# A change to a kernel

A Trainium2 kernel in raw Bass. Each change is traced through the code before it is run; then its result is given, and at the end why.

## The inputs

From the reference program:

~~~python
kernel_name = 'mk_flamingo_gated_d2_seqx_r8_b441f3'
~~~

The reference program's inputs, by name, type and shape:

~~~text
x: float32 [64, 128, 128]
ctx_1024: float32 [64, 77, 128]
mask_Bx1xSxS2_if1: int32 [64, 1, 128, 77]
mask_BxS2_ff1: float32 [64, 77]
g_xattn: float32 [2]
g_ffn: float32 [2]
L0_xattn_Wv: float32 [128, 128]
L0_xattn_Wk: float32 [128, 128]
L0_xattn_Wq: float32 [128, 128]
L0_xattn_Wo: float32 [128, 128]
L0_xattn_bo: float32 [128]
L0_ffn_router_w: float32 [128, 8]
L0_ffn_up_w: float32 [8, 128, 512]
L0_ffn_down_w: float32 [8, 512, 128]
L1_xattn_Wq: float32 [128, 128]
L1_xattn_bq: float32 [128]
L1_xattn_Wk: float32 [128, 128]
L1_xattn_bk: float32 [128]
L1_xattn_Wv: float32 [128, 128]
L1_xattn_bv: float32 [128]
L1_xattn_Wo: float32 [128, 128]
L1_xattn_bo: float32 [128]
L1_ffn_rw1: float32 [128, 512]
L1_ffn_rb1: float32 [512]
L1_ffn_rw2: float32 [512, 8]
L1_ffn_rb2: float32 [8]
L1_ffn_W1: float32 [8, 128, 512]
L1_ffn_b1: float32 [8, 512]
L1_ffn_W2: float32 [8, 512, 128]
L1_ffn_b2: float32 [8, 128]
~~~

## The kernel

This version passes the check below. Parts that the changes do not touch are left out, as marked.

~~~python
from contextlib import ExitStack
import numpy as np
import concourse.bass as bass
from concourse import mybir
F32 = mybir.dt.float32
F16 = mybir.dt.float16
BF16 = mybir.dt.bfloat16
I32 = mybir.dt.int32
ALU = mybir.AluOpType
ACT = mybir.ActivationFunctionType
AX = mybir.AxisListType.X
B, S, D = 64, 128, 128
K2 = 77
H, HD = 16, 8
G = 4
E, HID = 8, 512
C = HID // 128
TB = 4
# ... lines 19 to 24 stand in the diff
EPS = 1e-5
BQ, BK, BV, BO1, BO0, B2, RB2 = 0, 512, 1024, 1152, 1280, 1408, 1408 + E * D
NBIAS = RB2 + E
C_ID, C_NQ, C_NK, C_SEL, C_UP, C_LOW, C_HALF, C_EPS = 0, 128, 129, 130, 133, 197, 261, 265
NCONST = C_EPS + TB
def wait(eng, sem, value):
    if isinstance(value, int) and value <= 0:
        return
    eng.wait_ge(sem, value)
def loaded(i, p):
    return 8 * (i - p) + 16
def flamingo(nc, x, ctx_in, mask0, mask1, gates_in, consts, wq, wk, wv, wo, biases, rw0, up, down, rw1, rw2, b1, rb1, out):
    with ExitStack() as ctx:
        def sb(name, shape, dt):
            return ctx.enter_context(nc.sbuf_tensor(name, shape, dt))
        def sem(name):
            return ctx.enter_context(nc.semaphore(name))
        made = {}
        def shared_sem(name):
            if name not in made:
                made[name] = sem(name)
            return made[name]
        x_all = sb("x_all", [128, B, D], F32)
        cst = sb("cst", [128, NCONST], F32)
        ident_bf = sb("ident_bf", [128, 128], BF16)
        ones_all = sb("ones_all", [128, 128], BF16)
        ones_bf = ones_all[0:3, :]
        tg = sb("tg", [128, 4], F32)
# ... lines 53 to 56 left out
        bias_bf = sb("bias_bf", [3, NBIAS], BF16)
# ... lines 58 to 64 left out
        rw0_hl = sb("rw0_hl", [128, 2, E], F16)
        rw1_hl = sb("rw1_hl", [128, 2, HID], F16)
        rw2_hl = sb("rw2_hl", [128, 2, C, E], F16)
# ... lines 68 to 73 left out
        xn = sb("xn", [128, 2, D], F32)
# ... lines 75 to 79 left out
        v_s = sb("v_s", [K2, 2, H, 32], F32)
        mx = sb("mx", [128, H], F32)
        sd = sb("sd", [128, 4, G, K2], F32)
        NP, NPT = H * K2, H * 128
        shared = sb("shared", [128, max(NP + NPT, 2 * C * TOK)], F32)
        p_s = shared[:, 0:NP].rearrange("q (j g k) -> q j g k", j=4, g=G)
        pt_s = shared[0:K2, NP:NP + NPT].rearrange("k (j g q) -> k j g q", j=4, g=G)
# ... lines 87 to 93 stand in the diff
        h32 = sb("h32", [128, C, TOK], F32)
        h_hl = shared[:, 0:2 * C * TOK].bitcast(F16).rearrange("p (a t c n) -> p a t c n", a=2, t=2, c=C)
        lg = sb("lg", [128, TB, E], F32)
        cmp_a = sb("cmp_a", [128, TB, E, E], F32)
        cmp_b = sb("cmp_b", [128, TB, E, E], F32)
        rank = sb("rank", [128, TB, E], F32)
        lmax = sb("lmax", [128, TB], F32)
        lsum = sb("lsum", [128, TB], F32)
        gate = sb("gate", [128, B, E], F32)
        ps_s = ctx.enter_context(nc.psum_tensor("ps_s", [128, 4, 512], F32))
        ps_a = ctx.enter_context(nc.psum_tensor("ps_a", [128, 512], F32))
        ps_b = ctx.enter_context(nc.psum_tensor("ps_b", [128, 512], F32))
        ps_6 = ctx.enter_context(nc.psum_tensor("ps_6", [128, 512], F32))
        ps_7 = ctx.enter_context(nc.psum_tensor("ps_7", [128, 512], F32))
        ident = cst[:, C_ID:C_ID + 128]
# ... lines 109 to 112 left out
        progs = {k: [] for k in ("sp", "act", "dve", "pool", "pe")}
        def setup_sp(sp):
            sp.dma_start(cst[:, :], consts).then_inc(m["setup_ld"], 16)
            sp.dma_start(tg[:, :], gates_in.partition_broadcast(128)).then_inc(m["setup_ld"], 16)
# ... lines 117 to 130 left out
        rb1_f = small_w[:, o:o + C]
# ... lines 132 to 149 left out
        def setup_dve(dve):
# ... lines 151 to 157 left out
            nc.vector.tensor_scalar(wq_s[:, :, :, :], wq_s[:, :, :, :], float(INV), None, ALU.mult).then_inc(m["const_ok"], 1)
# ... lines 159 to 180 left out
            sp.wait_ge(m["const_ok"], NCONST_OK)
            for k in range(3):
                sp.dma_start(pen1[k:k + 1, :, :], pen_parts[:, k, :]).then_inc(m["pen_moved"], 16)
        def attention(layer):
            o = layer * B
            n = ("x_ld0", "x_ld1", "ctx_ld0", "ctx_ld1", "mask_ld0", "mask_ld1", "pen", "st1", "st2", "st3", "st4", "xn", "xct", "xct_ev", "q", "q_hi", "q_st",
                 "kv", "v_ev", "k_hi", "k_st", "s", "mx", "sd", "p", "pt0", "pt1", "pt2", "pt3", "pe0", "pe1", "pe2", "pe3",
# ... lines 188 to 195 stand in the diff
                    sp.dma_start(x_all[:, bass.ds(i - o, 1), :], x[bass.ds(i - o, 1), :, :].rearrange("b s d -> s b d")).then_inc(s[f"x_ld{p}"], 16)
                wait(sp, s["xct"], xct_of(i - 2))
                sp.dma_start(ctx_s[:, p, :], ctx_in[bass.ds(i - o, 1), :, :].rearrange("b s d -> s (b d)")).then_inc(s[f"ctx_ld{p}"], 16)
                if layer == 0:
                    wait(sp, s["pen"], i - 1)
                    sp.dma_start(mask_s[:, p, :], mask0[bass.ds(i - o, 1), 0, :, :].rearrange("b s k -> s (b k)")).then_inc(s[f"mask_ld{p}"], 16)
            def sp_prog(sp):
# ... lines 203 to 209 stand in the diff
                    pen_sp(sp)
                with sp.Fori(o + 2, o + B - 1, 2) as i:
                    load(sp, i, 0)
                    load(sp, i + 1, 1)
            def pool_batch(pool, i, p):
                if layer == 0:
                    wait(pool, s[f"mask_ld{p}"], loaded(i, p))
                    wait(pool, s["s"], i - 1)
                wait(pool, s["st2"], i + 1)
                nc.gpsimd.tensor_tensor(rstd[:, p, :], mv[:, p, 1:2], cst[:, C_EPS:C_EPS + 1], ALU.add).then_inc(s["st3"], 1)
                if layer == 0:
# ... lines 221 to 234 stand in the diff
                pe.wait_ge(s[f"ctx_ld{p}"], loaded(i, p))
                nc.tensor.transpose(ps_7[:, 128:256], xn[:, p, :], ident)
                return nc.tensor.transpose(ps_7[:, 256:256 + K2], ctx_s[:, p, :], ident[0:K2, 0:K2])
            def prob_transposes(j, sem_):
                ps = (ps_a, ps_b)[j % 2]
# ... lines 240 to 249 stand in the diff
                        o_ = ps_6[:, g * 128:(g + 1) * 128]
                        mm = nc.tensor.matmul(o_, wq_s[:, layer, g, :], xc_t[:, p, 128:256], start=True, stop=layer == 0)
                        if layer:
                            mm = nc.tensor.matmul(o_, bias_bf[:, BQ + g * 128:BQ + (g + 1) * 128], ones_bf[:, :], start=False, stop=True)
                    mm.then_inc(s["q"], 1)
                if tail:
                    pe.wait_ge(s["pe2"], t + 1)
                    pe.wait_ge(s["pe3"], t + 1)
                    for g in range(G):
                        for j in range(4):
# ... lines 260 to 266 stand in the diff
                        nc.tensor.matmul(o_, wk_s[:, layer, g, :], xc_t[:, p, 256:256 + K2], start=True, stop=layer == 0)
                        if layer:
                            nc.tensor.matmul(o_, bias_bf[:, BK + g * 128:BK + (g + 1) * 128], ones_bf[:, 0:K2], start=False, stop=True)
                    o_ = ps_6[0:K2, G * K2:G * K2 + 128]
                    mm = nc.tensor.matmul(o_, xc_t[:, p, 256:256 + K2], wv_s[:, layer, :], start=True, stop=layer == 0)
                    if layer:
                        mm = nc.tensor.matmul(o_, ones_bf[:, 0:K2], bias_bf[:, BV:BV + 128], start=False, stop=True)
                    mm.then_inc(s["kv"], 1)
                if tail:
                    pe.wait_ge(s["u_ev"], t + 1)
                    wait(pe, s["x_new"], t)
                    for g in range(G):
                        mm = nc.tensor.transpose(ps_7[:, g * 128:(g + 1) * 128], u_s[:, g, :], ident)
                    mm.then_inc(s["ut"], 1)
                if mid:
                    pe.wait_ge(s["p"], k + 1)
# ... lines 283 to 302 stand in the diff
                            nc.tensor.matmul(o_, ident_bf[:, :], pen0[:, p:p + 1, :].broadcast_to([128, G, K2]), start=True, stop=True)
                        else:
                            nc.tensor.matmul(o_, ones_all[:, :], pen1[:, bass.ds(i - o, 1), :].broadcast_to([128, G, K2]), start=True, stop=True)
                    for g in range(G):
                        for j in range(4):
                            r = 32 * j
                            mm = nc.tensor.matmul(ps_s[:, j, g * K2:(g + 1) * K2], q_st[r:r + 32, g, :], k_st[r:r + 32, g, :],
                                                  start=False, stop=True, skip_group_check=True)
                    mm.then_inc(s["s"], 1)
                if tail:
                    pe.wait_ge(s["xct_ev"], xct_of(i + 1))
                    nc.tensor.matmul(ps_7[:, 0:128], xc_t[:, q, 0:128], wo_s[:, layer, :], start=True, stop=False)
                    bo = BO1 if layer else BO0
                    nc.tensor.matmul(ps_7[:, 0:128], ones_bf[:, :], bias_bf[:, bo:bo + 128], start=False, stop=True).then_inc(s["o"], 1)
                if mid:
# ... lines 318 to 333 stand in the diff
                    pe.wait_ge(m["const_ok"], NCONST_OK)
# ... lines 335 to 368 stand in the diff
                    nc.scalar.activation(pt_s[:, j, :, :].rearrange("k g q -> k (g q)"), ps[0:K2, :], ACT.Copy).then_inc(s[f"pe{j}"], 1)
# ... lines 370 to 388 stand in the diff
                if layer == 0:
                    wait(dve, s[f"x_ld{p}"], loaded(i, p))
                wait(dve, s["xn"], i - 1)
                nc.vector.bn_stats(stats[:, p, :], xb).then_inc(s["st1"], 1)
            def norm_aggregate(p):
                nc.vector.bn_aggr(mv[:, p, :], stats[:, p, :]).then_inc(s["st2"], 1)
            def normalise(dve, i, p, n):
                wait(dve, s["st1"], n)
                wait(dve, s["st4"], i + 1)
# ... lines 398 to 420 stand in the diff
                    nc.vector.reciprocal(rden[:, :], ut[:, :, HD]).then_inc(s["rden"], 1)
# ... lines 422 to 453 stand in the diff
            progs["pe"].append(pe_prog)
            progs["act"].append(act_prog)
# ... lines 456 to 592 stand in the diff
        def experts(layer):
            o = layer * NBLK
            n = ("w_ld", "w_hi", "w_lo", "up", "h_ev", "h_hi", "h_lo", "y", "x_new")
            s = {k: shared_sem("f_" + k) for k in n}
            ups = [shared_sem(f"f_up{c}") for c in range(C)]
# ... lines 598 to 607 stand in the diff
            def split_weights(act, dve):
                for k, dst in enumerate((up_hl[:, :, :, :], down_hl[:, :, :, :, :].rearrange("p t e c d -> p t e (c d)"))):
                    if act is not None:
                        act.wait_ge(s["w_ld"], 16 * (2 * layer + k + 1))
                        nc.scalar.activation(dst[:, 0], stage[:, :, :], ACT.Copy).then_inc(s["w_hi"], 1)
                    else:
                        dve.wait_ge(s["w_hi"], 2 * layer + k + 1)
                        nc.vector.tensor_tensor(dst[:, 1], stage[:, :, :], dst[:, 0], ALU.subtract).then_inc(s["w_lo"], 1)
            def pe_prog(pe):
                pe.wait_ge(m["phase_end"], base)
                pe.wait_ge(s["w_lo"], 2 * layer + 2)
                def up_products(i, e, u):
                    for c in range(C):
                        wait(pe, evs[c], u)
                        for k, (a, w) in enumerate(((0, 0), (1, 0), (0, 1))):
                            mm = nc.tensor.matmul(ps_s[:, c, :], up_hl[:, w, e, c * 128:(c + 1) * 128],
                                                  xt_hl[:, a, bass.ds((i - o) * TOK, TOK)], start=k == 0, stop=k == 2)
                        mm.then_inc(ups[c], 1)
                def down_products(e, u):
                    ps = (ps_a, ps_b)[e % 2]
                    pe.wait_ge(los[C - 1], u + 1)
                    wait(pe, s["x_new"], u - 1)
# ... lines 630 to 658 left out
            def act_prog(act):
                act.wait_ge(m["phase_end"], base)
                split_weights(act, None)
                with act.Fori(o, o + NBLK) as i:
                    for e in range(E):
                        u = i * E + e
                        for c in range(C):
                            act.wait_ge(ups[c], u + 1)
                            act.wait_ge(los[c], u)
                            if layer:
                                nc.scalar.activation(h32[:, c, :], ps_s[:, c, :], ACT.Relu, bias=b1_f[:, e, c:c + 1]).then_inc(evs[c], 1)
                            else:
                                nc.scalar.activation(h32[:, c, :], ps_s[:, c, :], ACT.Gelu_apprx_tanh).then_inc(evs[c], 1)
                phase_end(act)
            def pool_prog(pool):
                pool.wait_ge(m["phase_end"], base)
                phase_end(pool)
            def dve_prog(dve):
                dve.wait_ge(m["phase_end"], base)
                split_weights(None, dve)
                def hidden(e, u):
                    for c in range(C):
                        dve.wait_ge(evs[c], u + 1)
                        if c == 0:
                            wait(dve, s["y"], u - 1)
                        nc.vector.tensor_copy(h_hl[:, e % 2, 0, c, :], h32[:, c, :]).then_inc(his[c], 1)
                        dve.wait_ge(his[c], u + 1)
                        nc.vector.tensor_tensor(h_hl[:, e % 2, 1, c, :], h32[:, c, :], h_hl[:, e % 2, 0, c, :], ALU.subtract).then_inc(los[c], 1)
                def residual(i, e, u):
                    ps = (ps_a, ps_b)[e % 2]
                    dve.wait_ge(s["y"], u + 1)
                    wait(dve, s["x_new"], u)
                    for b in range(TB):
                        xb = x_all[:, bass.ds((i - o) * TB + b, 1), :].rearrange("s b d -> s (b d)")
                        gb = gate[:, bass.ds((i - o) * TB + b, 1), e:e + 1].rearrange("s b e -> s (b e)")
                        ins = nc.vector.scalar_tensor_tensor(xb, ps[:, b * 128:(b + 1) * 128], gb, xb, ALU.mult, ALU.add)
                    ins.then_inc(s["x_new"], 1)
                hidden(0, o * E)
                for e in range(E):
                    hidden((e + 1) % 2, o * E + e + 1)
                    residual(o, e, o * E + e)
                with dve.Fori(o + 1, o + NBLK - 1) as i:
                    for e in range(E):
                        hidden((e + 1) % 2, i * E + e + 1)
                        residual(i, e, i * E + e)
                i = o + NBLK - 1
                for e in range(E):
                    if e < E - 1:
                        hidden((e + 1) % 2, i * E + e + 1)
                    residual(i, e, i * E + e)
                phase_end(dve)
            progs["sp"].append(sp_prog)
            progs["pool"].append(pool_prog)
            progs["pe"].append(pe_prog)
            progs["act"].append(act_prog)
# ... lines 714 to 723 stand in the diff
        @block.sync
        def _(sp):
            for f in progs["sp"]:
                f(sp)
            store(sp)
        @block.gpsimd
# ... lines 730 to 756 left out
        both = [stack(a[f"L{l}_xattn_{name}"], G).T.reshape(D, G, 128) for l in range(2)]
# ... lines 758 to 760 left out
    bias = np.concatenate([
        stack(a["L1_xattn_bq"], 0), stack(a["L1_xattn_bk"], 0), a["L1_xattn_bv"], a["L1_xattn_bo"], a["L0_xattn_bo"],
        a["L1_ffn_b2"].reshape(-1), a["L1_ffn_rb2"]])
# ... lines 764 to 792 left out
~~~

## The check

Each version is built for the chip and then run in the instruction-level simulator with its race detector on. The run must end, and the outputs must be finite and agree with the reference within bounds. A version can fail by a data race, a semaphore race, a deadlock, NaN or inf, wrong values, a read of memory that it has not written, or a refusal by the build. The simulator fills memory that was never written with NaN and refuses most reads of bytes that still belong to an earlier tile.

## Change 1, to the kernel above

~~~diff
--- before.py
+++ after.py
@@ -19,6 +19,7 @@
 NBLK = B // TB
 TOK = TB * S
 TOPK = (4, 2)
+FREE = 320
 INV = 1.0 / np.sqrt(np.float32(HD))
 PEN0 = float(-1e20 * INV)
 FMIN = float(np.finfo(np.float32).min)
@@ -87,7 +88,8 @@
         u_s = sb("u_s", [128, G, 128], F32)
         rden = sb("rden", [128, H], F32)
         an = sb("an", [128, H, HD], F32)
-        xn4 = sb("xn4", [128, 2, TB, D], F32)
+        xn4 = sb("xn4", [128, TB, D], F32)
+        hr_hl = sb("hr_hl", [128, 2, C, 128], F16)
         wide = sb("wide", [128, B * S], F32)
         xt_hl = wide[:, :].bitcast(F16).rearrange("p (a n) -> p a n", a=2)
         bias_f = wide[0:3, 0:3 * NBIAS].rearrange("p (a n) -> p a n", a=3)
@@ -188,8 +190,27 @@
                  "u", "u_ev", "ut", "rden", "an", "o", "x_new")
             s = {k: shared_sem("a_" + k) for k in n}
             neg_q, neg_k = cst[:, C_NQ:C_NQ + 1], cst[:, C_NK:C_NK + 1]
+            CHAIN = 3 if layer else 1
+            rn = ("st", "st2", "st3", "st4", "xn", "xt", "hi", "lo", "hid", "h_ev", "h_hi", "h_lo", "l", "lg", "lmax", "sub", "exp",
+                  "cmp", "cmq", "cms", "rank", "sel", "prod", "sum", "rec", "gate")
+            z = {k: shared_sem("r_" + k) for k in rn}
+            OR = layer * NBLK
             def xct_of(i):
                 return i + 1 + 3 * layer
+            def on(i):
+                return not isinstance(i, int) or o <= i < o + B
+            def block_on(r):
+                return not isinstance(r, int) or OR <= r < OR + NBLK
+            def steps(eng, f):
+                for r in (0, 1):
+                    for b in range(TB):
+                        f(eng, OR + r, b)
+                with eng.Fori(OR + 2, OR + NBLK - 1) as r:
+                    for b in range(TB):
+                        f(eng, r, b)
+                for r in (NBLK - 1, NBLK, NBLK + 1):
+                    for b in range(TB):
+                        f(eng, OR + r, b)
             def load(sp, i, p):
                 if layer == 0:
                     wait(sp, s["st1"], i - 1)
@@ -203,7 +224,7 @@
                 if layer == 0:
                     setup_sp(sp)
                 else:
-                    sp.wait_ge(m["phase_end"], 3 * 4)
+                    sp.wait_ge(m["phase_end"], 2 * 4)
                 load(sp, o, 0)
                 load(sp, o + 1, 1)
                 if layer == 0:
@@ -221,14 +242,22 @@
                     nc.gpsimd.tensor_scalar(pen0[:, p, :], mask_s[:, p, :], 0, PEN0, ALU.is_equal, ALU.mult).then_inc(s["pen"], 1)
                 wait(pool, s["st3"], i + 1)
                 nc.gpsimd.tensor_tensor(rstd[:, p, :], rstd[:, p, :], cst[:, C_HALF:C_HALF + 1], ALU.pow).then_inc(s["st4"], 1)
+            def pool_step(pool, r, b):
+                i = r * TB + b
+                if b == 2 and block_on(r - 1):
+                    R = r - 1
+                    pool.wait_ge(z["st2"], R + 1)
+                    nc.gpsimd.tensor_tensor(rs4[:, :, 0], mv4[:, :, 1], cst[:, C_EPS:C_EPS + TB], ALU.add).then_inc(z["st3"], 1)
+                    pool.wait_ge(z["st3"], R + 1)
+                    nc.gpsimd.tensor_tensor(rs4[:, :, 0], rs4[:, :, 0], cst[:, C_HALF:C_HALF + TB], ALU.pow).then_inc(z["st4"], 1)
+                if on(i + 2):
+                    pool_batch(pool, i + 2, b % 2)
             def pool_prog(pool):
                 if layer == 0:
                     setup_pool(pool)
                 pool_batch(pool, o, 0)
                 pool_batch(pool, o + 1, 1)
-                with pool.Fori(o + 2, o + B - 1, 2) as i:
-                    pool_batch(pool, i, 0)
-                    pool_batch(pool, i + 1, 1)
+                steps(pool, pool_step)
                 phase_end(pool)
             def next_transposes(pe, i, p):
                 pe.wait_ge(s["xn"], i + 1)
@@ -240,10 +269,44 @@
                 for g in range(G):
                     mm = nc.tensor.transpose(ps[0:K2, g * 128:(g + 1) * 128], p_s[:, j, g, :], ident)
                 mm.then_inc(sem_, 1)
-            def front(pe, i, p, mid, tail):
+            def token_transposes(pe, R):
+                pe.wait_ge(z["xn"], R + 1)
+                if layer:
+                    wait(pe, z["h_ev"], R * TB - o)
+                for b in range(TB):
+                    mm = nc.tensor.transpose(ps_s[:, b, FREE:FREE + 128], xn4[:, b, :], ident)
+                mm.then_inc(z["xt"], 1)
+            def router_hidden(pe, R, b):
+                if b == 0:
+                    pe.wait_ge(z["hi"], R + 1)
+                    pe.wait_ge(z["lo"], R + 1)
+                else:
+                    pe.wait_ge(z["h_ev"], R * TB - o + b)
+                for c in range(C):
+                    for k, (a, w) in enumerate(((0, 0), (1, 0), (0, 1))):
+                        mm = nc.tensor.matmul(ps_s[:, c, FREE:FREE + 128], rw1_hl[:, w, c * 128:(c + 1) * 128],
+                                              xt_hl[:, a, bass.ds((R - OR) * TOK + b * 128, 128)], start=k == 0, stop=k == 2)
+                mm.then_inc(z["hid"], 1)
+            def router_logits(pe, R, b):
+                o_ = ps_s[:, 0, FREE + 128 + b * E:FREE + 128 + (b + 1) * E]
+                if layer == 0:
+                    for k, (a, w) in enumerate(((0, 0), (0, 1), (1, 0))):
+                        mm = nc.tensor.matmul(o_, xt_hl[:, a, bass.ds((R - OR) * TOK + b * 128, 128)], rw0_hl[:, w, :],
+                                              start=k == 0, stop=k == 2)
+                else:
+                    pe.wait_ge(z["h_lo"], R * TB - o + b + 1)
+                    nc.tensor.matmul(o_, ones_bf[:, :], bias_bf[:, RB2:RB2 + E], start=True, stop=False)
+                    for c in range(C):
+                        for k, (a, w) in enumerate(((0, 0), (0, 1), (1, 0))):
+                            mm = nc.tensor.matmul(o_, hr_hl[:, a, c, :], rw2_hl[:, w, c, :], start=False, stop=c == C - 1 and k == 2)
+                mm.then_inc(z["l"], 1)
+            def pe_step(pe, r, b):
+                i = r * TB + b
+                p = b % 2
                 q = 1 - p
                 k, t = i - 1, i - 2
-                if front_on(i):
+                mid, tail = on(k), on(t)
+                if on(i):
                     pe.wait_ge(s["xct_ev"], xct_of(i))
                     wait(pe, s["k_st"], i)
                     for g in range(G):
@@ -260,7 +323,13 @@
                             mm = nc.tensor.matmul(ps_a[32 * j:32 * j + 32, g * 128:(g + 1) * 128], v_s[:, p, 4 * g + j, :],
                                                   pt_s[:, j, g, :], start=True, stop=True)
                     mm.then_inc(s["u"], 1)
-                if front_on(i):
+                if b == 3 and block_on(r - 1):
+                    wait(pe, s["sd"], min(i, o + B) if isinstance(i, int) else i)
+                    token_transposes(pe, r - 1)
+                if layer and b < 3 and block_on(r - 2):
+                    wait(pe, s["sd"], min(i, o + B) if isinstance(i, int) else i)
+                    router_hidden(pe, r - 2, b + 1)
+                if on(i):
                     pe.wait_ge(s["q_st"], i + 1)
                     for g in range(G):
                         o_ = ps_6[:, g * K2:(g + 1) * K2]
@@ -283,20 +352,38 @@
                     prob_transposes(0, s["pt0"])
                     wait(pe, s["pe3"], k)
                     prob_transposes(1, s["pt1"])
+                if layer and block_on(r - 2):
+                    if b < 3:
+                        pe.wait_ge(z["h_ev"], (r - 2) * TB - o + b + 2)
+                    router_logits(pe, r - 2, b)
+                if layer and b == 3 and block_on(r - 1):
+                    router_hidden(pe, r - 1, 0)
+                if not layer and b == 0 and block_on(r - 2):
+                    pe.wait_ge(z["hi"], r - 1)
+                    pe.wait_ge(z["lo"], r - 1)
+                    for b_ in range(TB):
+                        router_logits(pe, r - 2, b_)
                 if tail:
                     pe.wait_ge(s["an"], t + 1)
                     mm = nc.tensor.transpose(ps_7[:, 0:128], an[:, :, :].rearrange("q h d -> q (h d)"), ident)
-                if front_on(i + 1):
+                if on(i + 1):
                     if not tail:
                         pe.wait_ge(s["xct_ev"], xct_of(i))
                     mm = next_transposes(pe, i + 1, q)
-                if tail or front_on(i + 1):
+                if tail or on(i + 1):
                     mm.then_inc(s["xct"], 1)
-                if front_on(i):
+                if on(i):
                     pe.wait_ge(s["k_st"], i + 1)
                     if layer == 0:
                         pe.wait_ge(s["pen"], i + 1)
                     wait(pe, s["sd"], i)
+                    if b == CHAIN and block_on(r - 2):
+                        pe.wait_ge(z["lg"], r - 1)
+                    if b == 3 and block_on(r - 1):
+                        if layer:
+                            pe.wait_ge(z["h_ev"], (r - 1) * TB - o + 1)
+                        else:
+                            pe.wait_ge(z["lo"], r)
                     for j in range(4):
                         o_ = ps_s[:, j, 0:G * K2].rearrange("q (g k) -> q g k", g=G)
                         if layer == 0:
@@ -318,16 +405,6 @@
                     for j in (2, 3):
                         pe.wait_ge(s[f"pe{j - 2}"], k + 1)
                         prob_transposes(j, s[f"pt{j}"])
-            def front_on(i):
-                return not isinstance(i, int) or i < o + B
-            def steps(eng, f):
-                for i in range(4):
-                    f(eng, o + i, i % 2, i > 0, i > 1)
-                with eng.Fori(o + 4, o + B - 3, 2) as i:
-                    f(eng, i, 0, True, True)
-                    f(eng, i + 1, 1, True, True)
-                for i in range(B - 2, B + 2):
-                    f(eng, o + i, i % 2, i < B + 1, True)
             def pe_prog(pe):
                 if layer == 0:
                     pe.wait_ge(m["setup_ld"], NLD)
@@ -335,34 +412,49 @@
                     pe.wait_ge(m["bias_ok"], BIAS_STEPS)
                 else:
                     pe.wait_ge(m["pen_moved"], 48)
-                    pe.wait_ge(m["phase_end"], 3 * 4)
+                    pe.wait_ge(m["phase_end"], 2 * 4)
                 next_transposes(pe, o, 0).then_inc(s["xct"], 1)
-                steps(pe, front)
+                steps(pe, pe_step)
                 phase_end(pe)
             def evacuate_transposes(act, i, p, first, last):
                 act.wait_ge(s["xct"], xct_of(i))
                 nc.scalar.activation(xc_t[:, p, first:last], ps_7[:, first:last], ACT.Copy).then_inc(s["xct_ev"], 1)
-            def act_batch(act, i, p, mid, tail):
+            def router_relu(act, R, b):
+                act.wait_ge(z["hid"], R * TB - o + b + 1)
+                wait(act, z["h_lo"], R * TB - o + b)
+                for c in range(C):
+                    ins = nc.scalar.activation(h32[:, c, 0:128], ps_s[:, c, FREE:FREE + 128], ACT.Relu, bias=rb1_f[:, c:c + 1])
+                ins.then_inc(z["h_ev"], 1)
+            def act_step(act, r, b):
+                i = r * TB + b
+                p = b % 2
                 q = 1 - p
                 k, t = i - 1, i - 2
-                if front_on(i):
+                mid, tail = on(k), on(t)
+                if on(i):
                     act.wait_ge(s["q"], i + 1)
                     wait(act, s["q_st"], i)
                     nc.scalar.activation(q_hi[:, :, :].rearrange("p g q -> p (g q)"), ps_6[:, :], ACT.Copy).then_inc(s["q_hi"], 1)
                 if tail:
                     act.wait_ge(s["u"], t + 1)
                     nc.scalar.activation(u_s[:, :, :].rearrange("p g q -> p (g q)"), ps_a[:, :], ACT.Copy).then_inc(s["u_ev"], 1)
+                if b == 3 and block_on(r - 1):
+                    act.wait_ge(z["xt"], r)
+                    nc.scalar.activation(xt_hl[:, 0, bass.ds((r - 1 - OR) * TOK, TOK)].rearrange("d (b s) -> d b s", b=TB),
+                                         ps_s[:, :, FREE:FREE + 128], ACT.Copy).then_inc(z["hi"], 1)
                 if mid:
                     act.wait_ge(s["sd"], k + 1)
                     wait(act, s["pt3"], k)
                     nc.scalar.activation(p_s[:, :, :, :].rearrange("q j g k -> q (j g k)"), sd[:, :, :, :].rearrange("q j g k -> q (j g k)"),
                                          ACT.Exp).then_inc(s["p"], 1)
-                if front_on(i):
+                if on(i):
                     act.wait_ge(s["kv"], i + 1)
                     nc.scalar.activation(v_s[:, p, :, 0:HD], ps_6[0:K2, G * K2:G * K2 + 128].rearrange("k (h d) -> k h d", h=H),
                                          ACT.Copy).then_inc(s["v_ev"], 1)
                     wait(act, s["k_st"], i)
                     nc.scalar.activation(k_hi[:, :, :].rearrange("p g k -> p (g k)"), ps_6[:, 0:G * K2], ACT.Copy).then_inc(s["k_hi"], 1)
+                if layer and b < 3 and block_on(r - 2):
+                    router_relu(act, r - 2, b + 1)
                 def evacuate(j):
                     act.wait_ge(s[f"pt{j}"], k + 1)
                     ps = (ps_a, ps_b)[j % 2]
@@ -370,19 +462,25 @@
                 if mid:
                     evacuate(0)
                     evacuate(1)
-                if tail or front_on(i + 1):
-                    evacuate_transposes(act, i + 1, q, 0 if tail else 128, 256 + K2 if front_on(i + 1) else 128)
+                if tail or on(i + 1):
+                    evacuate_transposes(act, i + 1, q, 0 if tail else 128, 256 + K2 if on(i + 1) else 128)
+                if layer and b == 3 and block_on(r - 1):
+                    router_relu(act, r - 1, 0)
                 if mid:
                     evacuate(2)
+                if b == CHAIN and block_on(r - 2):
+                    act.wait_ge(z["sub"], r - 1)
+                    nc.scalar.activation(lg[:, :, :], lg[:, :, :], ACT.Exp).then_inc(z["exp"], 1)
+                if mid:
                     evacuate(3)
             def act_prog(act):
                 if layer == 0:
                     setup_act(act)
                     act.wait_ge(m["const_ok"], NCONST_OK)
                 else:
-                    act.wait_ge(m["phase_end"], 3 * 4)
+                    act.wait_ge(m["phase_end"], 2 * 4)
                 evacuate_transposes(act, o, 0, 128, 256 + K2)
-                steps(act, act_batch)
+                steps(act, act_step)
                 phase_end(act)
             def norm_stats(dve, i, p):
                 xb = x_all[:, bass.ds(i - o, 1), :].rearrange("s b d -> s (b d)")
@@ -398,23 +496,86 @@
                 wait(dve, s["xct"], xct_of(i - 2))
                 nc.vector.tensor_scalar(xn[:, p, :], x_all[:, bass.ds(i - o, 1), :].rearrange("s b d -> s (b d)"), mv[:, p, 0:1], rstd[:, p, :],
                                         ALU.subtract, ALU.mult).then_inc(s["xn"], 1)
-            def dve_batch(dve, i, p, mid, tail):
+            def router_pick(dve, R):
+                dve.wait_ge(z["l"], (R - OR) * 4 + 4 + 4 * OR)
+                nc.vector.tensor_copy(lg[:, :, :].rearrange("p b e -> p (b e)"), ps_s[:, 0, FREE + 128:FREE + 128 + TB * E]).then_inc(z["lg"], 1)
+                dve.wait_ge(z["lg"], R + 1)
+                mine = lg[:, :, :].unsqueeze(3).broadcast_to([128, TB, E, E])
+                other = lg[:, :, :].unsqueeze(2).broadcast_to([128, TB, E, E])
+                for b in range(TB):
+                    nc.vector.tensor_tensor(cmp_a[:, b], other[:, b], mine[:, b], ALU.is_gt)
+                    ins = nc.vector.tensor_tensor(cmp_b[:, b], other[:, b], mine[:, b], ALU.is_equal)
+                ins.then_inc(z["cmp"], 1)
+                nc.vector.tensor_reduce(lmax[:, :], lg[:, :, :], AX, ALU.max).then_inc(z["lmax"], 1)
+                dve.wait_ge(z["lmax"], R + 1)
+                nc.vector.tensor_tensor(lg[:, :, :], lg[:, :, :], lmax[:, :].unsqueeze(2).broadcast_to([128, TB, E]), ALU.subtract).then_inc(z["sub"], 1)
+                dve.wait_ge(z["cmp"], R + 1)
+                low = cst[:, C_LOW:C_LOW + 64].rearrange("p (a b) -> p a b", a=E)
+                for b in range(TB):
+                    ins = nc.vector.tensor_tensor(cmp_b[:, b], cmp_b[:, b], low, ALU.mult)
+                ins.then_inc(z["cmq"], 1)
+                dve.wait_ge(z["cmq"], R + 1)
+                nc.vector.tensor_tensor(cmp_a[:, :, :, :], cmp_a[:, :, :, :], cmp_b[:, :, :, :], ALU.add).then_inc(z["cms"], 1)
+                dve.wait_ge(z["cms"], R + 1)
+                nc.vector.tensor_reduce(rank[:, :, :], cmp_a[:, :, :, :], AX, ALU.add).then_inc(z["rank"], 1)
+                dve.wait_ge(z["rank"], R + 1)
+                nc.vector.tensor_scalar(rank[:, :, :], rank[:, :, :], float(TOPK[layer]), None, ALU.is_lt).then_inc(z["sel"], 1)
+            def router_gates(dve, R):
+                dve.wait_ge(z["sel"], R + 1)
+                dve.wait_ge(z["exp"], R + 1)
+                nc.vector.tensor_tensor(lg[:, :, :], lg[:, :, :], rank[:, :, :], ALU.mult).then_inc(z["prod"], 1)
+                dve.wait_ge(z["prod"], R + 1)
+                nc.vector.tensor_reduce(lsum[:, :], lg[:, :, :], AX, ALU.add).then_inc(z["sum"], 1)
+                dve.wait_ge(z["sum"], R + 1)
+                nc.vector.reciprocal(lsum[:, :], lsum[:, :]).then_inc(z["rec"], 1)
+                dve.wait_ge(z["rec"], R + 1)
+                nc.vector.scalar_tensor_tensor(gate[:, bass.ds((R - OR) * TB, TB), :], lg[:, :, :], tg[:, 2 + layer:3 + layer],
+                                               lsum[:, :].unsqueeze(2).broadcast_to([128, TB, E]), ALU.mult, ALU.mult).then_inc(z["gate"], 1)
+            def router_split(dve, R, b):
+                dve.wait_ge(z["h_ev"], R * TB - o + b + 1)
+                wait(dve, z["l"], R * TB + b)
+                nc.vector.tensor_copy(hr_hl[:, 0], h32[:, :, 0:128]).then_inc(z["h_hi"], 1)
+                dve.wait_ge(z["h_hi"], R * TB - o + b + 1)
+                nc.vector.tensor_tensor(hr_hl[:, 1], h32[:, :, 0:128], hr_hl[:, 0], ALU.subtract).then_inc(z["h_lo"], 1)
+            def token_rows(R, b):
+                return x_all[:, bass.ds((R - OR) * TB + b, 1), :].rearrange("s b d -> s (b d)")
+            def dve_step(dve, r, b):
+                i = r * TB + b
+                p = b % 2
                 q = 1 - p
                 t = i - 2
-                if front_on(i):
+                tail = on(t)
+                if on(i):
                     dve.wait_ge(s["q_hi"], i + 1)
                     nc.vector.scalar_tensor_tensor(q_st[:, :, :].rearrange("p g q -> p (g q)"), q_hi[:, :, :].rearrange("p g q -> p (g q)"), neg_q,
                                                    ps_6[:, :], ALU.mult, ALU.add).then_inc(s["q_st"], 1)
-                if front_on(i + 2):
+                if b == 2 and block_on(r - 1):
+                    dve.wait_ge(s["x_new"], t)
+                    for b_ in range(TB):
+                        ins = nc.vector.bn_stats(st4[:, b_, :], token_rows(r - 1, b_))
+                    ins.then_inc(z["st"], 1)
+                if on(i + 2):
                     norm_stats(dve, i + 2, p)
-                if front_on(i + 1):
-                    normalise(dve, i + 1, q, i + 3 if front_on(i + 2) else 0)
-                if front_on(i + 2):
+                if on(i + 1):
+                    normalise(dve, i + 1, q, i + 3 if on(i + 2) else 0)
+                if on(i + 2):
                     norm_aggregate(p)
-                if front_on(i):
+                if layer and block_on(r - 2):
+                    router_split(dve, r - 2, b)
+                if on(i):
                     dve.wait_ge(s["k_hi"], i + 1)
                     nc.vector.scalar_tensor_tensor(k_st[:, :, :].rearrange("p g k -> p (g k)"), k_hi[:, :, :].rearrange("p g k -> p (g k)"), neg_k,
                                                    ps_6[:, 0:G * K2], ALU.mult, ALU.add).then_inc(s["k_st"], 1)
+                if b == 2 and block_on(r - 1):
+                    dve.wait_ge(z["st"], r)
+                    nc.vector.memset(lmax[:, :], 0.0)
+                    for b_ in range(TB):
+                        ins = nc.vector.bn_aggr(mv4[:, b_, :], st4[:, b_, :])
+                    ins.then_inc(z["st2"], 1)
+                if b == 3 and block_on(r - 1):
+                    dve.wait_ge(z["hi"], r)
+                    xt = xt_hl[:, :, bass.ds((r - 1 - OR) * TOK, TOK)].rearrange("d a (b s) -> d a b s", b=TB)
+                    nc.vector.tensor_tensor(xt[:, 1], ps_s[:, :, FREE:FREE + 128], xt[:, 0], ALU.subtract).then_inc(z["lo"], 1)
                 if tail:
                     dve.wait_ge(s["ut"], t + 1)
                     ut = ps_7[:, :].rearrange("q (h r) -> q h r", r=32)
@@ -422,32 +583,41 @@
                     dve.wait_ge(s["rden"], t + 1)
                     nc.vector.tensor_tensor(an[:, :, :], ut[:, :, 0:HD], rden[:, :].unsqueeze(2).broadcast_to([128, H, HD]),
                                             ALU.mult).then_inc(s["an"], 1)
+                if b == CHAIN and block_on(r - 2):
+                    router_pick(dve, r - 2)
                 sc = ps_s[:, :, 0:G * K2].rearrange("q j (g k) -> q j g k", g=G)
-                if front_on(i):
+                if on(i):
                     dve.wait_ge(s["s"], i + 1)
                     nc.vector.tensor_reduce(mx[:, :].rearrange("q (j g) -> q j g", j=4), sc, AX, ALU.max).then_inc(s["mx"], 1)
                 if tail:
                     dve.wait_ge(s["o"], t + 1)
                     xb = x_all[:, bass.ds(t - o, 1), :].rearrange("s b d -> s (b d)")
                     nc.vector.scalar_tensor_tensor(xb, ps_7[:, 0:128], tg[:, layer:layer + 1], xb, ALU.mult, ALU.add).then_inc(s["x_new"], 1)
-                if front_on(i):
+                if b == 2 and block_on(r - 1):
+                    dve.wait_ge(z["st4"], r)
+                    for b_ in range(TB):
+                        ins = nc.vector.tensor_scalar(xn4[:, b_, :], token_rows(r - 1, b_), mv4[:, b_, 0:1], rs4[:, b_, :], ALU.subtract, ALU.mult)
+                    ins.then_inc(z["xn"], 1)
+                if on(i):
                     dve.wait_ge(s["mx"], i + 1)
                     wait(dve, s["p"], i)
                     nc.vector.tensor_tensor(sd[:, :, :, :], sc, mx[:, :].rearrange("q (j g) -> q j g", j=4).unsqueeze(3).broadcast_to([128, 4, G, K2]),
                                             ALU.subtract).then_inc(s["sd"], 1)
+                if b == CHAIN and block_on(r - 2):
+                    router_gates(dve, r - 2)
             def dve_prog(dve):
                 if layer == 0:
                     setup_dve(dve)
                     dve.wait_ge(m["const_ok"], NCONST_OK)
                 else:
-                    dve.wait_ge(m["phase_end"], 3 * 4)
+                    dve.wait_ge(m["phase_end"], 2 * 4)
                 norm_stats(dve, o, 0)
                 norm_stats(dve, o + 1, 1)
                 dve.wait_ge(s["st1"], o + 2)
                 norm_aggregate(0)
                 norm_aggregate(1)
                 normalise(dve, o, 0, 0)
-                steps(dve, dve_batch)
+                steps(dve, dve_step)
                 phase_end(dve)
             progs["sp"].append(sp_prog)
             progs["pool"].append(pool_prog)
@@ -456,137 +626,6 @@
             progs["dve"].append(dve_prog)
         def phase_end(eng):
             eng.drain().then_inc(m["phase_end"], 1)
-        def router(layer):
-            o = layer * NBLK
-            n = ("st", "st2", "st3", "st4", "xn", "xt", "hi", "lo", "h", "h_ev", "h_hi", "h_lo", "l", "lg", "lmax", "sub", "exp",
-                 "cmp", "cmq", "cms", "cmt", "rank", "sel", "prod", "sum", "rec", "gate")
-            s = {k: shared_sem("r_" + k) for k in n}
-            base = (1 + 3 * layer) * 4 if layer == 0 else 4 * 4
-            def pool_prog(pool):
-                pool.wait_ge(m["phase_end"], base)
-                with pool.Fori(o, o + NBLK) as i:
-                    pool.wait_ge(s["st2"], i + 1)
-                    nc.gpsimd.tensor_tensor(rs4[:, :, 0], mv4[:, :, 1], cst[:, C_EPS:C_EPS + TB], ALU.add).then_inc(s["st3"], 1)
-                    pool.wait_ge(s["st3"], i + 1)
-                    nc.gpsimd.tensor_tensor(rs4[:, :, 0], rs4[:, :, 0], cst[:, C_HALF:C_HALF + TB], ALU.pow).then_inc(s["st4"], 1)
-                phase_end(pool)
-            def pe_prog(pe):
-                pe.wait_ge(m["phase_end"], base)
-                with pe.Fori(o, o + NBLK) as i:
-                    pe.wait_ge(s["xn"], i + 1)
-                    pe.wait_ge(s["lo"], i)
-                    for b in range(TB):
-                        mm = nc.tensor.transpose(ps_6[:, b * 128:(b + 1) * 128], xn4[:, 0, b, :], ident)
-                    mm.then_inc(s["xt"], 1)
-                    pe.wait_ge(s["hi"], i + 1)
-                    pe.wait_ge(s["lo"], i + 1)
-                    if layer == 0:
-                        pe.wait_ge(s["lg"], i)
-                        for b in range(TB):
-                            for k, (a, w) in enumerate(((0, 0), (0, 1), (1, 0))):
-                                mm = nc.tensor.matmul(ps_7[:, b * E:(b + 1) * E], xt_hl[:, a, bass.ds((i - o) * TOK + b * 128, 128)],
-                                                      rw0_hl[:, w, :], start=k == 0, stop=k == 2)
-                        mm.then_inc(s["l"], 1)
-                    else:
-                        pe.wait_ge(s["h_ev"], i - o)
-                        for c in range(C):
-                            for k, (a, w) in enumerate(((0, 0), (1, 0), (0, 1))):
-                                mm = nc.tensor.matmul(ps_s[:, c, :], rw1_hl[:, w, c * 128:(c + 1) * 128],
-                                                      xt_hl[:, a, bass.ds((i - o) * TOK, TOK)], start=k == 0, stop=k == 2)
-                        mm.then_inc(s["h"], 1)
-                        pe.wait_ge(s["h_lo"], i - o + 1)
-                        pe.wait_ge(s["lg"], i)
-                        for b in range(TB):
-                            o_ = ps_7[:, b * E:(b + 1) * E]
-                            nc.tensor.matmul(o_, ones_bf[:, :], bias_bf[:, RB2:RB2 + E], start=True, stop=False)
-                            for c in range(C):
-                                for k, (a, w) in enumerate(((0, 0), (0, 1), (1, 0))):
-                                    mm = nc.tensor.matmul(o_, h_hl[:, 0, a, c, b * 128:(b + 1) * 128], rw2_hl[:, w, c, :],
-                                                          start=False, stop=c == C - 1 and k == 2)
-                        mm.then_inc(s["l"], 1)
-                phase_end(pe)
-            def act_prog(act):
-                act.wait_ge(m["phase_end"], base)
-                with act.Fori(o, o + NBLK) as i:
-                    act.wait_ge(s["xt"], i + 1)
-                    nc.scalar.activation(xt_hl[:, 0, bass.ds((i - o) * TOK, TOK)], ps_6[:, :], ACT.Copy).then_inc(s["hi"], 1)
-                    if layer:
-                        act.wait_ge(s["h"], i - o + 1)
-                        act.wait_ge(s["h_lo"], i - o)
-                        for c in range(C):
-                            ins = nc.scalar.activation(h32[:, c, :], ps_s[:, c, :], ACT.Relu, bias=rb1_f[:, c:c + 1])
-                        ins.then_inc(s["h_ev"], 1)
-                    act.wait_ge(s["sub"], i + 1)
-                    nc.scalar.activation(lg[:, :, :], lg[:, :, :], ACT.Exp).then_inc(s["exp"], 1)
-                phase_end(act)
-            def dve_prog(dve):
-                dve.wait_ge(m["phase_end"], base)
-                up_tri = cst[:, C_UP:C_UP + 64].rearrange("p (a b) -> p a b", a=E).unsqueeze(1).broadcast_to([128, TB, E, E])
-                with dve.Fori(o, o + NBLK) as i:
-                    dve.wait_ge(s["xn"], i)
-                    for b in range(TB):
-                        xb = x_all[:, bass.ds((i - o) * TB + b, 1), :].rearrange("s b d -> s (b d)")
-                        ins = nc.vector.bn_stats(st4[:, b, :], xb)
-                    ins.then_inc(s["st"], 1)
-                    dve.wait_ge(s["st"], i + 1)
-                    nc.vector.memset(lmax[:, :], 0.0)
-                    for b in range(TB):
-                        ins = nc.vector.bn_aggr(mv4[:, b, :], st4[:, b, :])
-                    ins.then_inc(s["st2"], 1)
-                    dve.wait_ge(s["st4"], i + 1)
-                    dve.wait_ge(s["xt"], i)
-                    for b in range(TB):
-                        xb = x_all[:, bass.ds((i - o) * TB + b, 1), :].rearrange("s b d -> s (b d)")
-                        ins = nc.vector.tensor_scalar(xn4[:, 0, b, :], xb, mv4[:, b, 0:1], rs4[:, b, :], ALU.subtract, ALU.mult)
-                    ins.then_inc(s["xn"], 1)
-                    dve.wait_ge(s["hi"], i + 1)
-                    nc.vector.tensor_tensor(xt_hl[:, 1, bass.ds((i - o) * TOK, TOK)], ps_6[:, :], xt_hl[:, 0, bass.ds((i - o) * TOK, TOK)],
-                                            ALU.subtract).then_inc(s["lo"], 1)
-                    if layer:
-                        dve.wait_ge(s["h_ev"], i - o + 1)
-                        dve.wait_ge(s["l"], i)
-                        nc.vector.tensor_copy(h_hl[:, 0, 0], h32[:, :, :]).then_inc(s["h_hi"], 1)
-                        dve.wait_ge(s["h_hi"], i - o + 1)
-                        nc.vector.tensor_tensor(h_hl[:, 0, 1], h32[:, :, :], h_hl[:, 0, 0], ALU.subtract).then_inc(s["h_lo"], 1)
-                    dve.wait_ge(s["l"], i + 1)
-                    dve.wait_ge(s["gate"], i)
-                    nc.vector.tensor_copy(lg[:, :, :].rearrange("p b e -> p (b e)"), ps_7[:, 0:TB * E]).then_inc(s["lg"], 1)
-                    dve.wait_ge(s["lg"], i + 1)
-                    mine = lg[:, :, :].unsqueeze(3).broadcast_to([128, TB, E, E])
-                    other = lg[:, :, :].unsqueeze(2).broadcast_to([128, TB, E, E])
-                    for b in range(TB):
-                        nc.vector.tensor_tensor(cmp_a[:, b], other[:, b], mine[:, b], ALU.is_gt)
-                        ins = nc.vector.tensor_tensor(cmp_b[:, b], other[:, b], mine[:, b], ALU.is_equal)
-                    ins.then_inc(s["cmp"], 1)
-                    nc.vector.tensor_reduce(lmax[:, :], lg[:, :, :], AX, ALU.max).then_inc(s["lmax"], 1)
-                    dve.wait_ge(s["cmp"], i + 1)
-                    low = cst[:, C_LOW:C_LOW + 64].rearrange("p (a b) -> p a b", a=E)
-                    for b in range(TB):
-                        ins = nc.vector.tensor_tensor(cmp_b[:, b], cmp_b[:, b], low, ALU.mult)
-                    ins.then_inc(s["cmq"], 1)
-                    dve.wait_ge(s["cmq"], i + 1)
-                    nc.vector.tensor_tensor(cmp_a[:, :, :, :], cmp_a[:, :, :, :], cmp_b[:, :, :, :], ALU.add).then_inc(s["cms"], 1)
-                    dve.wait_ge(s["cms"], i + 1)
-                    nc.vector.tensor_reduce(rank[:, :, :], cmp_a[:, :, :, :], AX, ALU.add).then_inc(s["rank"], 1)
-                    dve.wait_ge(s["lmax"], i + 1)
-                    nc.vector.tensor_tensor(lg[:, :, :], lg[:, :, :], lmax[:, :].unsqueeze(2).broadcast_to([128, TB, E]), ALU.subtract).then_inc(s["sub"], 1)
-                    dve.wait_ge(s["rank"], i + 1)
-                    nc.vector.tensor_scalar(rank[:, :, :], rank[:, :, :], float(TOPK[layer]), None, ALU.is_lt).then_inc(s["sel"], 1)
-                    dve.wait_ge(s["sel"], i + 1)
-                    dve.wait_ge(s["exp"], i + 1)
-                    nc.vector.tensor_tensor(lg[:, :, :], lg[:, :, :], rank[:, :, :], ALU.mult).then_inc(s["prod"], 1)
-                    dve.wait_ge(s["prod"], i + 1)
-                    nc.vector.tensor_reduce(lsum[:, :], lg[:, :, :], AX, ALU.add).then_inc(s["sum"], 1)
-                    dve.wait_ge(s["sum"], i + 1)
-                    nc.vector.reciprocal(lsum[:, :], lsum[:, :]).then_inc(s["rec"], 1)
-                    dve.wait_ge(s["rec"], i + 1)
-                    nc.vector.scalar_tensor_tensor(gate[:, bass.ds((i - o) * TB, TB), :], lg[:, :, :], tg[:, 2 + layer:3 + layer],
-                                                   lsum[:, :].unsqueeze(2).broadcast_to([128, TB, E]), ALU.mult, ALU.mult).then_inc(s["gate"], 1)
-                phase_end(dve)
-            progs["pool"].append(pool_prog)
-            progs["pe"].append(pe_prog)
-            progs["act"].append(act_prog)
-            progs["dve"].append(dve_prog)
         st4 = sb("st4", [128, TB, 6], F32)
         mv4 = sb("mv4", [128, TB, 2], F32)
         rs4 = sb("rs4", [128, TB, 1], F32)
@@ -598,10 +637,10 @@
             evs = [shared_sem(f"f_ev{c}") for c in range(C)]
             his = [shared_sem(f"f_hi{c}") for c in range(C)]
             los = [shared_sem(f"f_lo{c}") for c in range(C)]
-            base = (2 + 3 * layer) * 4
+            base = (1 + 2 * layer) * 4
             def sp_prog(sp):
                 if layer:
-                    sp.wait_ge(m["phase_end"], 3 * 4)
+                    sp.wait_ge(m["phase_end"], 2 * 4)
                 sp.dma_start(stage[:, :, :], up[layer]).then_inc(s["w_ld"], 16)
                 sp.wait_ge(s["w_lo"], 2 * layer + 1)
                 sp.dma_start(stage[:, :, :], down[layer]).then_inc(s["w_ld"], 16)
@@ -714,10 +753,9 @@
             progs["dve"].append(dve_prog)
         for layer in range(2):
             attention(layer)
-            router(layer)
             experts(layer)
         def store(sp):
-            sp.wait_ge(m["phase_end"], 6 * 4)
+            sp.wait_ge(m["phase_end"], 4 * 4)
             for k in range(8):
                 sp.dma_start(out[k * 8:(k + 1) * 8].rearrange("b s d -> s b d"), x_all[:, k * 8:(k + 1) * 8, :]).then_inc(m["out_st"], 16)
             sp.wait_ge(m["out_st"], 128)
~~~

### Trace

1. Hunks in order.
- `FREE = 320`; `xn4` loses its parity dimension; new `hr_hl` [128,2,C,128] F16.
- The `r_*` semaphores move into `attention` as `z`; new `steps` over (r, b) with i = 4r+b.
- `phase_end` counts go from 12 to 8, 24 to 16, and `base` becomes 4 and 12.
- `pool_step` takes the `rs4` work.
- PE writes token transposes and router hidden into `ps_s[:, *, 320:448]` and logits into `ps_s[:, 0, 448:480]`. The scores occupy `ps_s[:, j, 0:308]` of the same four banks.
- ACT gains the `hi` copy, `router_relu` and the `lg` Exp. DVE gains the stats, `lo`, `router_split`, `router_pick` and `router_gates`.
- `router` is removed, along with its waits on `xn`, `xt`, `lo`, `lg`, `gate` and `h_ev`.

2. Counts. Four phases with four engines each give 4, 8, 12, 16, which match the new constants. `steps` covers r = 0, 1, then 2..14, then 15, 16, 17. In `Fori`, i runs 8..59, so i+2 ≤ 61 is in range, and R = r−2 ≥ 0. Columns 308, 448 and 480 all fit inside 512. `z["l"]` gets 4 increments per block in both layers, so `router_pick` waits 4R+4, which is 68 for R = 16.

3. Written-bits. The Trainium skill (PSUM — Partial Sum Buffer) states that a `start` matmul clears the bits of its whole bank. Each score group opens with the penalty matmul (`start=True`), followed at once by its `start=False` matmuls with no router matmul in between. Each hidden group and logit group is likewise contiguous. Logits of earlier b keep their data, since only bits are cleared. The values are intact.

4. Bank sharing in layer 0. The same skill page says any two engines on one bank and quadrant collide, disjoint columns and read against read included.
- Token transposes (b=3) wait `z["xn"]` and `s["sd"] >= i`, so DVE's last score read (batch i−1) is complete.
- ACT's `hi` copy waits `z["xt"]`. DVE's `lo` waits `z["hi"]`. The scores wait `z["lo"] >= r`.
- Logits (b=0) write bank 0. Do they overlap DVE's `sd` of batch i−1? They follow `pe.wait_ge(s["p"], k + 1)`, and ACT issues that Exp after `s["sd"] >= k+1 = i`. Ordered. At r=17 `mid` is off and no scores remain.
- `router_pick` (b=1) reads bank 0 after `z["l"]`. Its wait sits in step (r,1), while PE's scores of step (r,0) are read by DVE earlier in program order. The scores of (r,1) wait `z["lg"] >= r-1`. The transposes at (r,3) come after that wait on PE. At r=16, 17 the scores are off: `lg` of R=14 precedes the `xn` chain of (16,2), and `z["xn"]` comes after `z["st4"]`, `z["st2"]` and DVE's own `z["lg"]` wait. Closed.

5. Bank sharing in layer 1.
- `router_hidden(b+1)` waits `sd >= i` and `h_ev >= R*4-64+b+1`. Relu follows `z["hid"]`. Logits(b) wait `h_ev >= +b+2`, so the relu just started is finished before logits and scores.
- At b=3, logits(3) write bank 0 after the token transposes, while ACT's `hi` and DVE's `lo` read it. With `mid` on, `s["p"]` orders ACT, because `hi` is issued before the Exp and the ScalarE queue is FIFO. What orders DVE's `lo`? Logits(3) waits `z["h_lo"] >= (r-2)*4-64+4`. DVE increments that in `router_split` at step (r,3), which is issued before `lo`. `pe.wait_ge(z["lo"], R + 1)` comes only afterwards, in `router_hidden(r-1, 0)`.
- First trip: r=18, b=3, i=75. PE issues 13 matmuls into `ps_s[:,0,472:480]` after `h_lo >= 4` and `p >= 75`. DVE reads `ps_s[:, :, 320:448]` after `k_st` (waits `k_hi >= 76`) and `hi >= 18`. ACT issues `k_hi` after the Exp, so both sides are released at about the same point. No semaphore lies between the PE write and the DVE read.
- No intervening PE wait helps: `u_ev`, `x_new >= t`, `p` and `pe3` all precede `lo`. The prob transposes even delay the logits towards it.
- This is a PE write against a DVE read in bank 0 on disjoint columns, unordered on every block r = 18..32. At r=32, `mid` (k=130) is off, so ACT's `hi` read is unordered against the logits as well.
- `router_pick` reads 448:480 after `l`, while `router_hidden(r-1,0)` writes bank 0 columns 320:448 right after logits(3), with waits only on `hi` and `lo`. `z["lg"]` is waited later, before the scores. The `lg` copy follows `lo`, `rden` and `an` on DVE; `s["ut"]` was incremented earlier, so DVE is free to reach it while the hidden matmuls for c=0 run, and ACT's relu read afterwards is also unordered against it. This is a second conflict.

6. Same-engine hazards that lost their waits (layer 0, met earlier). The Trainium skill (VectorE: DVE Perf Modes) warns that consecutive DVE ops need a semaphore for read-after-write.
- `memset(lmax)` at (r,2) follows `dve.wait_ge(z["st"], r)`. The earlier `lmax` reader `sub` was confirmed through `z["exp"]`. The next `lmax` reduce comes after later DVE waits on its own semaphores.
- `lg` overwrite: the old `gate >= i` wait is gone, but DVE waits on its later `rden`, `mx` and `st` in between.
- In `router_pick`, `sub` writes `lg` after `z["lmax"]`, and that reduce was issued after the compares. ACT's Exp follows `sub`.
- `bn_stats` at (r,2): the last row is batch 4r−1, whose `x_new` count is 4r = t, so `x_new >= t` covers it.
- `xn4` rewrite: the previous transposes are covered through `xt`, `hi` and DVE's `lo`. `rs4` and `mv4` chain through `st2` and `st4`.

7. Deadlock. Take layer 0, b=1: PE scores wait `lg`. DVE reaches `router_pick` after `ut` and `an`, which PE supplies earlier. `router_gates` needs ACT's Exp, issued after `evacuate(2)`, which needs `pt2`, which comes after the scores and `o`; all of these are reachable. In layer 1, `router_split(b)` waits the relu from the previous step and `l` of logits(b−1), both earlier. ACT's relu(b+1) waits `h_lo` from `router_split(b)`, which comes before `k_st` on DVE and after `normalise`. ACT issues `k_hi` before the relu, so there is no cycle.

8. Aliasing. `bias_f` shares `wide` with `xt_hl`, which is now written during attention 0. PE waits `m["bias_ok"]` before its first step, and `hi` depends on PE. The lines that convert the bias are left out. `hr_hl` is written by `router_split` before logits wait `h_lo`. It adds 2 KiB and `xn4` frees 2 KiB, so net SBUF is unchanged.

9. Weighing. Counts, values and liveness hold, and layer 0 is ordered. Layer 1 has PE writes to bank 0 of `ps_s` that no wait orders against DVE reads of that bank: logits(3) against `lo`, and hidden(0) against the `lg` copy. The missing order holds on every block, first at r=18, b=3. The columns are disjoint, so the outcome rests on bank-level detection. The forecast is a PSUM bank conflict.

Verdict before the run: it fails with a data race (chance of passing: 15 in 100).

### Result

The version failed with a data race.

~~~text
PsumBankConflict: PSUM bank conflict (core 0): DVE READ(ps_s) and the earlier PE WRITE(ps_s) both use PSUM bank 0, partitions 0-31, and nothing orders them: the earlier instruction is PE instruction #13379 and engine DVE is only synchronized with PE instructions through #13354.
Prior Instruction I-9310 :  PE Matmult out=[dt.float32@ps_s_set+472:[[2048, 128], [1, 8]]] in=[dt.float16@rw2_hl_set+24:[[64, 128], [1, 8]], dt.float16@hr_hl_set+896:[[1024, 128], [1, 128]]] start_tensor_calc=False stop_tensor_calc=True tile_size=(128, 128) tile_position=(0, 0)  update:S[r_l]++1
Current Instruction I-3635 : DVE TensorTensor out=[dt.float16@wide_set:R[DVE_tmp_3646][[16384, 128], [1, 512]]] in=[dt.float32@ps_s_set+320:[[2048, 128], [512, 4], [1, 128]], dt.float16@wide_set:R[DVE_tmp_3640][[16384, 128], [1, 512]]] op=AluOpType.subtract  update:S[r_lo]++1
~~~

## Trying a fix

Step 5 found it: PE #13379 is a `logits(3)` matmul into `ps_s+472`, while DVE's `lo`, reading from `ps_s+320`, is synchronized only through #13354. A repair needs PE to await `lo`; step 5's second conflict needs `lg` before `router_hidden(pe, r - 1, 0)`.

~~~diff
--- before.py
+++ after.py
@@ -356,6 +356,9 @@
                     if b < 3:
                         pe.wait_ge(z["h_ev"], (r - 2) * TB - o + b + 2)
+                    elif block_on(r - 1):
+                        pe.wait_ge(z["lo"], r)
                     router_logits(pe, r - 2, b)
                 if layer and b == 3 and block_on(r - 1):
+                    pe.wait_ge(z["lg"], r - 1)
                     router_hidden(pe, r - 1, 0)
                 if not layer and b == 0 and block_on(r - 2):
~~~

`lo >= r` also orders ACT's `hi`, for which DVE waits first. `lg >= r - 1` ends the copy before the hidden matmuls and relu; at r=17, layer 0's 16 counts satisfy it. The new risk is deadlock, but `lo` needs only transposes, kv and earlier logits, and `lg` only `ut` and `l`, all supplied earlier on PE. A later fault beyond r=18 may still be hidden, though no other unordered pair is visible. Chance of passing: 86 in 100.

The patched version passed the check.

The run confirms that the two waits together clear the report; neither wait ran alone, nor was the patched version run on a chip. The patch cures the fault and gives up the overlap of logits(3) with `lo` and of hidden(0) with the `lg` copy. Moving the `lo` wait of `router_hidden` ahead of logits(3) would serve in place of the first added wait (not run). "`lo` needs only transposes, kv and earlier logits" is false: it also follows `q_st` and the relu of `router_hidden`. Likewise `lg` does not need only `ut` and `l`, since DVE issues its copy after `lo`.

## Why change 1 failed

The Trainium skill (PSUM — Partial Sum Buffer) gives the deciding rule: two engines on one bank and quadrant must be ordered even on disjoint columns. Before the change the router read `ps_6`, wrote logits to `ps_7` and waited on `s["lo"]` first. By that page a chip is harmed when the two accesses overlap: `PSUM_COLLISION`, status 1004 and mostly wrong read data (not run on a chip).

The trace in hindsight. Step 5 decided it. The result settles the doubt in step 9: disjoint columns of one bank are reported as a conflict. The message confirms the layer-1 pair but names no trip, so r = 18 is only likely. The second conflict of step 5 was not reported. The patched version does not have it, because it adds `z["lg"] >= r - 1` before `router_hidden(pe, r - 1, 0)`. Step 7 is wrong that PE supplies `an`: DVE writes it, and PE supplies only `ut`; its conclusion stands. Step 8's ordering of `bias_f` against `xt_hl` rested on left-out lines.

To carry over. When a phase is folded into spare columns of PSUM banks already in use, list every engine's access to each bank per step. Check that each pair on different engines that shares a bank and a quadrant is ordered by semaphore waits, direct or through other engines, disjoint columns included.
